# First version of a post-norm block (latent attention, then a mixed two-expert FFN) on five hand-synchronised engines

A Trainium2 kernel in raw Bass, reviewed for correctness before it was run.

## The reference

~~~python
import numpy as np
import jax
import jax.numpy as jnp
def _softmax(x, axis=-1):
    return jax.nn.softmax(x, axis=axis)
def _gelu(x):
    return jax.nn.gelu(x, approximate=True)
def _silu(x):
    return jax.nn.silu(x)
def _sigmoid(x):
    return jax.nn.sigmoid(x)
def _layernorm(x, axis=-1, eps=1e-05):
    m = jnp.mean(x, axis=axis, keepdims=True)
    v = jnp.var(x, axis=axis, keepdims=True)
    return (x - m) / jnp.sqrt(v + eps)
def _scatter_add(tgt, idx, src, axis=0):
    return tgt.at[idx].add(src)
def _segment_sum(src, seg, n):
    return jax.ops.segment_sum(src, seg, n)
kernel_name = 'mk_seq_postln_d1_jaxref_r8_aeb6fc'
def setup_inputs(seed: int=0):
    np.random.seed(seed)
    _w = jnp.asarray
    def _L0_attn_setup():
        import jax, jax.numpy as jnp
        import numpy as np
        D_MODEL, N_HEADS, N_KV, HEAD_DIM, D_LAT = (128, 8, 2, 128, 32)
        N_REP = N_HEADS // N_KV
        B, T = (2, 256)
        key = jax.random.key(seed)
        ks = jax.random.split(key, 8)
        s = lambda fan_in: 1.0 / np.sqrt(fan_in)
        return {'x': jax.random.normal(ks[0], (B, T, D_MODEL), jnp.float32), 'wq': jax.random.normal(ks[1], (D_MODEL, N_HEADS * HEAD_DIM), jnp.float32) * s(D_MODEL), 'wk_down': jax.random.normal(ks[2], (D_MODEL, N_KV * D_LAT), jnp.float32) * s(D_MODEL), 'wv_down': jax.random.normal(ks[3], (D_MODEL, N_KV * D_LAT), jnp.float32) * s(D_MODEL), 'wk_up': jax.random.normal(ks[4], (D_LAT, HEAD_DIM), jnp.float32) * s(D_LAT), 'wv_up': jax.random.normal(ks[5], (D_LAT, HEAD_DIM), jnp.float32) * s(D_LAT), 'wo': jax.random.normal(ks[6], (N_HEADS * HEAD_DIM, D_MODEL), jnp.float32) * s(N_HEADS * HEAD_DIM)}
    _L0_attn_in = _L0_attn_setup()
    def _L0_ffn_setup():
        import jax, jax.numpy as jnp
        import numpy as np
        TOP_K = 2
        EPS = 1e-05
        def layer_norm(x, g, b):
            mu = jnp.mean(x, axis=-1, keepdims=True)
            var = jnp.mean(jnp.square(x - mu), axis=-1, keepdims=True)
            return (x - mu) * jax.lax.rsqrt(var + EPS) * g + b
        key = jax.random.key(seed)
        ks = jax.random.split(key, 12)
        B, S, D, F, E = (2, 256, 128, 512, 8)
        std = 0.02
        return {'x': jax.random.normal(ks[0], (B, S, D), jnp.float32), 'g1': jnp.ones((D,), jnp.float32), 'be1': jnp.zeros((D,), jnp.float32), 'mix_w': jax.random.normal(ks[1], (D, D), jnp.float32) * std, 'mix_b': jnp.zeros((D,), jnp.float32), 'g2': jnp.ones((D,), jnp.float32), 'be2': jnp.zeros((D,), jnp.float32), 'router_w': jax.random.normal(ks[2], (D, E), jnp.float32) * std, 'w1': jax.random.normal(ks[3], (E, D, F), jnp.float32) * std, 'b1': jnp.zeros((E, F), jnp.float32), 'w2': jax.random.normal(ks[4], (E, F, D), jnp.float32) * std, 'b2': jnp.zeros((E, D), jnp.float32)}
    _L0_ffn_in = _L0_ffn_setup()
    _d = {'L0_attn_x': _L0_attn_in['x'], 'L0_attn_wq': _L0_attn_in['wq'], 'L0_attn_wk_down': _L0_attn_in['wk_down'], 'L0_attn_wv_down': _L0_attn_in['wv_down'], 'L0_attn_wk_up': _L0_attn_in['wk_up'], 'L0_attn_wv_up': _L0_attn_in['wv_up'], 'L0_attn_wo': _L0_attn_in['wo'], 'L0_ffn_g1': _L0_ffn_in['g1'], 'L0_ffn_be1': _L0_ffn_in['be1'], 'L0_ffn_mix_w': _L0_ffn_in['mix_w'], 'L0_ffn_mix_b': _L0_ffn_in['mix_b'], 'L0_ffn_g2': _L0_ffn_in['g2'], 'L0_ffn_be2': _L0_ffn_in['be2'], 'L0_ffn_router_w': _L0_ffn_in['router_w'], 'L0_ffn_w1': _L0_ffn_in['w1'], 'L0_ffn_b1': _L0_ffn_in['b1'], 'L0_ffn_w2': _L0_ffn_in['w2'], 'L0_ffn_b2': _L0_ffn_in['b2']}
    _x0 = _d['L0_attn_x']
    _d['L0_attn_x'] = jax.random.normal(jax.random.fold_in(jax.random.key(seed), 1), (32, 256, 128), dtype=_x0.dtype)
    del _x0
    return _d
def reference(L0_attn_x, L0_attn_wq, L0_attn_wk_down, L0_attn_wv_down, L0_attn_wk_up, L0_attn_wv_up, L0_attn_wo, L0_ffn_g1, L0_ffn_be1, L0_ffn_mix_w, L0_ffn_mix_b, L0_ffn_g2, L0_ffn_be2, L0_ffn_router_w, L0_ffn_w1, L0_ffn_b1, L0_ffn_w2, L0_ffn_b2):
    def _L0_attn_ref(x, wq, wk_down, wv_down, wk_up, wv_up, wo):
        import jax, jax.numpy as jnp
        import numpy as np
        D_MODEL, N_HEADS, N_KV, HEAD_DIM, D_LAT = (128, 8, 2, 128, 32)
        N_REP = N_HEADS // N_KV
        B, T = (2, 256)
        Bq, Tq, _ = x.shape
        scale = HEAD_DIM ** (-0.5)
        q = (x @ wq).reshape(Bq, Tq, N_KV, N_REP, HEAD_DIM)
        k_lat = (x @ wk_down).reshape(Bq, Tq, N_KV, D_LAT)
        v_lat = (x @ wv_down).reshape(Bq, Tq, N_KV, D_LAT)
        k = jnp.einsum('bkhl,ld->bkhd', k_lat, wk_up)
        v = jnp.einsum('bkhl,ld->bkhd', v_lat, wv_up)
        scores = jnp.einsum('bqhrd,bkhd->bhrqk', q, k) * scale
        causal = jnp.tril(jnp.ones((Tq, Tq), dtype=bool))
        scores = jnp.where(causal, scores, jnp.finfo(scores.dtype).min)
        probs = jax.nn.softmax(scores, axis=-1)
        y = jnp.einsum('bhrqk,bkhd->bqhrd', probs, v)
        y = y.reshape(Bq, Tq, N_HEADS * HEAD_DIM)
        return y @ wo
    def _L0_ffn_ref(x, g1, be1, mix_w, mix_b, g2, be2, router_w, w1, b1, w2, b2):
        import jax, jax.numpy as jnp
        import numpy as np
        TOP_K = 2
        EPS = 1e-05
        def layer_norm(x, g, b):
            mu = jnp.mean(x, axis=-1, keepdims=True)
            var = jnp.mean(jnp.square(x - mu), axis=-1, keepdims=True)
            return (x - mu) * jax.lax.rsqrt(var + EPS) * g + b
        res = x
        n = layer_norm(x, g1, be1)
        x = res + n + (n @ mix_w + mix_b)
        res = x
        n = layer_norm(x, g2, be2)
        B, S, D = n.shape
        E = w1.shape[0]
        flat = n.reshape(-1, D)
        probs = jax.nn.softmax(flat @ router_w, axis=-1)
        topw, topi = jax.lax.top_k(probs, TOP_K)
        combine = jnp.sum(jax.nn.one_hot(topi, E, dtype=flat.dtype) * topw[..., None], axis=1)
        h = jax.nn.silu(jnp.einsum('td,edf->tef', flat, w1) + b1)
        y = jnp.einsum('tef,efd->ted', h, w2) + b2
        out = jnp.einsum('te,ted->td', combine, y)
        return res + out.reshape(B, S, D)
    x = L0_attn_x
    x = _layernorm(x + _L0_attn_ref(x, L0_attn_wq, L0_attn_wk_down, L0_attn_wv_down, L0_attn_wk_up, L0_attn_wv_up, L0_attn_wo), axis=-1)
    x = _layernorm(x + _L0_ffn_ref(x, L0_ffn_g1, L0_ffn_be1, L0_ffn_mix_w, L0_ffn_mix_b, L0_ffn_g2, L0_ffn_be2, L0_ffn_router_w, L0_ffn_w1, L0_ffn_b1, L0_ffn_w2, L0_ffn_b2), axis=-1)
    return x
_drawn_inputs = setup_inputs
def setup_inputs(seed=0):
    import zlib
    import numpy as np
    out = dict(_drawn_inputs(seed))
    spreads = {'L0_ffn_g1': (1.0, 0.2),
     'L0_ffn_be1': (0.0, 0.1),
     'L0_ffn_mix_b': (0.0, 0.1),
     'L0_ffn_g2': (1.0, 0.6),
     'L0_ffn_be2': (0.0, 0.8),
     'L0_ffn_b1': (0.0, 0.8),
     'L0_ffn_b2': (0.0, 0.8)}
    factors = {'L0_ffn_router_w': 7.694, 'L0_ffn_w1': 8.0, 'L0_ffn_w2': 8.0}
    for name, (base, spread) in spreads.items():
        noise = np.random.default_rng([zlib.crc32(name.encode()), seed]).standard_normal(out[name].shape)
        drawn = base * np.exp(spread * noise) if base else spread * noise
        out[name] = jnp.asarray(drawn.astype(out[name].dtype))
    for name, factor in factors.items():
        out[name] = (out[name] * factor).astype(out[name].dtype)
    return out
~~~

## The kernel

A first version; none has passed the check yet.

The kernel runs the whole layer for 32 batches in two software-pipelined phases. Phase one folds the latent up-projections into the query and output weights, computes causal attention with float32r hi/lo splits, applies the first layer norm, the mixing step and the second inner norm, and collects router logits. Phase two routes all tokens in one pass, then streams eight experts per batch through up-projection, SiLU, down-projection and a weighted accumulation, followed by the final norm. Gains, biases and the identity residual are folded into weights at setup, and every cross-engine order is carried by counted semaphores.

~~~python
from contextlib import ExitStack
import concourse.bass as bass
from concourse import mybir
F32 = mybir.dt.float32
F32R = mybir.dt.float32r
BF16 = mybir.dt.bfloat16
ALU = mybir.AluOpType
ACT = mybir.ActivationFunctionType
AX = mybir.AxisListType
P = 128
EPS = 1e-5
MASKED = -1e30
HEADS = 8
GROUPS = 2
REP = HEADS // GROUPS
LAT = 32
EXPERTS = 8
ACT_HEADS = (0, 2, 3, 5, 6)
class Batch:
    def __init__(self, pair, off, count):
        self.pair, self.off, self.count = pair, off, count
        self.parity = off % 2
    def shift(self, d):
        return Batch(self.pair, self.off + d, self.count)
    def exists(self):
        return not isinstance(self.pair, int) or 0 <= 2 * self.pair + self.off < self.count
    def n(self, per, k=0):
        if per == 0:
            return k
        return self.pair * (2 * per) + (self.off * per + k)
    def uses(self, per=16):
        return self.pair * per + (self.off // 2 + 1) * per
def wait(eng, sem, value):
    if not isinstance(value, int) or value > 0:
        eng.wait_ge(sem, value)
def pairs_of(eng, batches, step, before=1, after=2):
    for i in range(-before, 2):
        step(Batch(0, i, batches))
    with eng.Fori(1, batches // 2 - 1) as j:
        step(Batch(j, 0, batches))
        step(Batch(j, 1, batches))
    for i in range(batches - 2, batches + after):
        step(Batch(0, i, batches))
def build(nc, x, wq, wk_down, wv_down, wk_up, wv_up, wo, g1, be1, mix_w, mix_b, g2, be2, router_w, w1, b1, w2, b2, out):
    NB, T, D = x.shape
    F = w1.shape[2]
    FT = F // P
    QT = T // P
    assert D == P and QT == 2 and NB % 2 == 0 and FT == 4
    TILES = NB * QT
    SCALE = float(P) ** -0.5
    HB = HEADS
    x_t = x.rearrange("b (t p) d -> b p t d", p=P)
    out_t = out.rearrange("b (t p) d -> b p t d", p=P)
    x2_d = nc.dram_tensor("x2_scratch", [NB, P, QT, D], F32).ap()
    z2t_d = nc.dram_tensor("z2t_scratch", [NB, P, T], F32).ap()
    with ExitStack() as ctx:
        def sb(name, shape, dt=F32):
            return ctx.enter_context(nc.sbuf_tensor(name, shape, dt))
        def sem(name):
            return ctx.enter_context(nc.semaphore(name))
        bank = [ctx.enter_context(nc.psum_tensor(f"bank{i}", [P, 512], F32)) for i in range(8)]
        SC, PT, YL, PA, PC = bank[0:2], bank[2:4], bank[4:6], bank[6], bank[7]
        ident = sb("ident", [P, P])
        ident_bf = sb("ident_bf", [P, P], BF16)
        mask_bf = sb("mask_bf", [P, P], BF16)
        half_neg = sb("half_neg", [P, QT])
        iota_down = sb("iota_down", [P, EXPERTS])
        wq_sb = sb("wq_sb", [P, HEADS, P])
        wo_sb = sb("wo_sb", [P, HEADS, P])
        wkv_sb = sb("wkv_sb", [P, 2, GROUPS, LAT])
        up_sb = sb("up_sb", [LAT, 2, P])
        vec_sb = sb("vec_sb", [36, P])
        upT = sb("upT", [P, 2, LAT])
        wqT = sb("wqT", [P, HEADS, P])
        absq = sb("absq", [P, HEADS, LAT])
        wq_hi = sb("wq_hi", [P, HEADS, 3, LAT], F32R)
        wq_lo = sb("wq_lo", [P, HEADS, 3, LAT], F32R)
        wkv_hi = sb("wkv_hi", [P, GROUPS, 4, LAT], F32R)
        wkv_lo = sb("wkv_lo", [P, GROUPS, 4, LAT], F32R)
        wvo = sb("wvo", [P, GROUPS, P])
        vecT = sb("vecT", [P, 36])
        mix_sb = sb("mix_sb", [P, P])
        mixb_bc = sb("mixb_bc", [P, P])
        m1 = sb("m1", [P, P])
        c1 = sb("c1", [P, P])
        rw_sb = sb("rw_sb", [P, EXPERTS])
        rg = sb("rg", [P, EXPERTS])
        rb = sb("rb", [P, EXPERTS])
        bcol = sb("bcol", [P, 2, P])
        w1_sb = sb("w1_sb", [P, EXPERTS, F])
        w2_sb = sb("w2_sb", [P, EXPERTS, FT, D])
        b2_bc = sb("b2_bc", [P, EXPERTS, D])
        b1T = sb("b1T", [P, EXPERTS * FT])
        xq = sb("xq", [P, 2, QT, D])
        xr = sb("xr", [P, 2, QT, D])
        xT_hi = sb("xT_hi", [P, T], F32R)
        xT_lo = sb("xT_lo", [P, T], F32R)
        qs = sb("qs", [P, 2, HEADS, T], F32R)
        ks = sb("ks", [P, 2, GROUPS, T], F32R)
        vT = sb("vT", [P, GROUPS, T])
        v_sb = sb("v_sb", [P, 2, QT, GROUPS, LAT])
        negm = sb("negm", [P, 2, QT, HEADS])
        sums = sb("sums", [P, 2, QT, HEADS])
        recips = sb("recips", [P, 2, QT, HEADS])
        recb = sb("recb", [P, QT, HEADS, LAT])
        probs = sb("probs", [P, 4, 3 * P])
        probsT = sb("probsT", [P, 4, 3 * P])
        rs_sb = sb("rs_sb", [P, GROUPS, T])
        ylT = sb("ylT", [P, GROUPS, T])
        a_sb = sb("a_sb", [P, QT, D])
        st1 = sb("st1", [P, QT, 6])
        mv1 = sb("mv1", [P, QT, 2])
        ve1 = sb("ve1", [P, QT])
        r1 = sb("r1", [P, QT])
        u1 = sb("u1", [P, 3, QT])
        rr1 = sb("rr1", [P, QT])
        x1 = sb("x1", [P, QT, D])
        x1c = sb("x1c", [P, QT, D])
        x1T = sb("x1T", [P, T])
        x2 = sb("x2", [P, 2, QT, D])
        st2 = sb("st2", [P, QT, 6])
        mv2 = sb("mv2", [P, QT, 2])
        ve2 = sb("ve2", [P, QT])
        r2 = sb("r2", [P, QT])
        z2 = sb("z2", [P, QT, D])
        z2T = sb("z2T", [P, 2, T])
        logits = sb("logits", [P, TILES, EXPERTS])
        rt = [sb(f"rt{i}", [P, TILES, EXPERTS]) for i in range(4)]
        rs1 = [sb(f"rs1_{i}", [P, TILES]) for i in range(4)]
        comb = sb("comb", [P, TILES, EXPERTS])
        zin = sb("zin", [P, 2, T])
        xin = sb("xin", [P, 2, QT, D])
        hT = sb("hT", [P, 2, FT, T])
        acc = sb("acc", [P, QT, D])
        st3 = sb("st3", [P, QT, 6])
        mv3 = sb("mv3", [P, QT, 2])
        ve3 = sb("ve3", [P, QT])
        r3 = sb("r3", [P, QT])
        o_sb = sb("o_sb", [P, 2, QT, D])
        names = ("w_in0 w_in1 w_in2 w_in3 w_in4 const_ready set_pe set_act set_dve xq_in0 xq_in1 xr_in0 xr_in1 "
                 "s1_pe s1_act s1_dve sc_done max_done exp_done pt_done pt_act pt_dve pv_done "
                 "s3_pe s3_act s3_dve s3_pool x2_out0 x2_out1 z_out0 z_out1 route_dve route_act "
                 "zin0 zin1 xin0 xin1 h_done silu_done y_done acc_done fin_dve fin_pool o_out0 o_out1").split()
        S = {n: sem(n) for n in names}
        xq_in = [S["xq_in0"], S["xq_in1"]]
        xr_in = [S["xr_in0"], S["xr_in1"]]
        x2_out = [S["x2_out0"], S["x2_out1"]]
        z_out = [S["z_out0"], S["z_out1"]]
        zin_s = [S["zin0"], S["zin1"]]
        xin_s = [S["xin0"], S["xin1"]]
        o_out = [S["o_out0"], S["o_out1"]]
        w_in = [S[f"w_in{i}"] for i in range(5)]
        const_ready, set_pe, set_act, set_dve = (S[n] for n in "const_ready set_pe set_act set_dve".split())
        s1_pe, s1_act, s1_dve = S["s1_pe"], S["s1_act"], S["s1_dve"]
        sc_done, max_done, exp_done, pt_done, pv_done = (S[n] for n in "sc_done max_done exp_done pt_done pv_done".split())
        pt_act, pt_dve = S["pt_act"], S["pt_dve"]
        s3_pe, s3_act, s3_dve, s3_pool = (S[n] for n in "s3_pe s3_act s3_dve s3_pool".split())
        route_dve, route_act = S["route_dve"], S["route_act"]
        h_done, silu_done, y_done, acc_done = (S[n] for n in "h_done silu_done y_done acc_done".split())
        fin_dve, fin_pool = S["fin_dve"], S["fin_pool"]
        NA = len(ACT_HEADS)
        ND = HEADS - NA
        S1 = 7
        PE3, ACT3, DVE3, POOL3 = 6, 3, 14, 14
        SET_DVE = 15
        def copied(eng, b, h):
            if h in ACT_HEADS:
                wait(eng, pt_act, b.n(NA, sum(k <= h for k in ACT_HEADS)))
            else:
                wait(eng, pt_dve, b.n(ND, sum(k <= h and k not in ACT_HEADS for k in range(HEADS))))
        def lag(b, h, d):
            return (b, h - d) if h >= d else (b.shift(-1), h - d + HEADS)
        block = ctx.enter_context(nc.Block())
        @block.sync
        def _(sp):
            sp.dma_start(wq_sb[:], wq.rearrange("d (h k) -> d h k", h=HEADS)).then_inc(w_in[0], 16)
            sp.dma_start(up_sb[:, 0, :], wk_up).then_inc(w_in[0], 16)
            sp.dma_start(up_sb[:, 1, :], wv_up).then_inc(w_in[0], 16)
            sp.dma_start(wkv_sb[:, 0], wk_down.rearrange("d (g l) -> d g l", g=GROUPS)).then_inc(w_in[0], 16)
            sp.dma_start(wkv_sb[:, 1], wv_down.rearrange("d (g l) -> d g l", g=GROUPS)).then_inc(w_in[0], 16)
            sp.dma_start(wo_sb[:], wo.rearrange("(h k) d -> k h d", h=HEADS)).then_inc(w_in[1], 16)
            sp.dma_start(vec_sb[0:32, :], b1.rearrange("e (f p) -> (e f) p", p=P)).then_inc(w_in[2], 16)
            for n, v in enumerate((g1, be1, g2, be2)):
                sp.dma_start(vec_sb[32 + n:33 + n, :], v.rearrange("(a d) -> a d", a=1)).then_inc(w_in[2], 16)
            sp.dma_start(mix_sb[:], mix_w).then_inc(w_in[2], 16)
            sp.dma_start(mixb_bc[:], mix_b.partition_broadcast(P)).then_inc(w_in[2], 16)
            sp.dma_start(rw_sb[:], router_w).then_inc(w_in[2], 16)
            sp.dma_start(w1_sb[:], w1.rearrange("e d f -> d e f")).then_inc(w_in[3], 16)
            sp.dma_start(w2_sb[:], w2.rearrange("e (f p) d -> p e f d", p=P)).then_inc(w_in[4], 16)
            sp.dma_start(b2_bc[:], b2.partition_broadcast(P)).then_inc(w_in[4], 16)
            def step(i):
                c, p = i.shift(1), i.shift(1).parity
                if c.exists():
                    wait(sp, s1_pe, c.n(S1, 1 - 2 * S1))
                    sp.dma_start(xq[:, p], x_t[dyn(c)]).then_inc(xq_in[p], 16)
                c, p = i, i.parity
                if c.exists():
                    wait(sp, s3_dve, c.n(DVE3, 3 - 2 * DVE3))
                    sp.dma_start(xr[:, p], x_t[dyn(c)]).then_inc(xr_in[p], 16)
                c, p = i.shift(-2), i.parity
                if c.exists():
                    wait(sp, s3_dve, c.n(DVE3, 9))
                    sp.dma_start(x2_d[dyn(c)], x2[:, p]).then_inc(x2_out[p], 16)
                    wait(sp, s3_act, c.n(ACT3, 3))
                    sp.dma_start(z2t_d[dyn(c)], z2T[:, p]).then_inc(z_out[p], 16)
            def dyn(c):
                return c.n(1)
            pairs_of(sp, NB, step)
            for p in range(2):
                sp.wait_ge(x2_out[p], 16 * NB // 2)
                sp.wait_ge(z_out[p], 16 * NB // 2)
            def step(i):
                c, p = i.shift(1), i.shift(1).parity
                if c.exists():
                    wait(sp, y_done, c.n(EXPERTS, -EXPERTS))
                    sp.dma_start(zin[:, p], z2t_d[dyn(c)]).then_inc(zin_s[p], 16)
                    wait(sp, fin_dve, c.n(6, -6))
                    sp.dma_start(xin[:, p], x2_d[dyn(c)]).then_inc(xin_s[p], 16)
                c, p = i.shift(-1), i.shift(-1).parity
                if c.exists():
                    wait(sp, fin_dve, c.n(6, 6))
                    sp.dma_start(out_t[dyn(c)], o_sb[:, p]).then_inc(o_out[p], 16)
            pairs_of(sp, NB, step, after=1)
            for p in range(2):
                sp.wait_ge(o_out[p], 16 * NB // 2)
        @block.gpsimd
        def _(pool):
            pool.memset(ident[:], 0.0).then_inc(const_ready, 1)
            pool.memset(mask_bf[:], 0.0).then_inc(const_ready, 1)
            pool.memset(half_neg[:], -0.5).then_inc(const_ready, 1)
            pool.iota(iota_down[:], pattern=[[-1, EXPERTS]], base=EXPERTS, channel_multiplier=0,
                      allow_small_or_imprecise_dtypes=True).then_inc(const_ready, 1)
            pool.wait_ge(const_ready, 4)
            pool.affine_select(out=ident[:], in_=ident[:], compare_op=ALU.not_equal, fill=1.0,
                               base=0, pattern=[[-1, P]], channel_multiplier=1).then_inc(const_ready, 1)
            pool.affine_select(out=mask_bf[:], in_=mask_bf[:], compare_op=ALU.is_ge, fill=MASKED,
                               base=0, pattern=[[-1, P]], channel_multiplier=1).then_inc(const_ready, 1)
            pool.wait_ge(const_ready, 6)
            pool.tensor_copy(ident_bf[:], ident[:]).then_inc(const_ready, 1)
            def step(i):
                c = i.shift(-1)
                if c.exists():
                    def then(ins, k):
                        ins.then_inc(s3_pool, 1)
                    wait(pool, s3_dve, c.n(DVE3, 1))
                    wait(pool, s3_pe, c.n(PE3, 1 - PE3))
                    then(pool.tensor_copy(recb[:], recips[:, c.parity].unsqueeze(3).broadcast_to([P, QT, HEADS, LAT])), 0)
                    wait(pool, s3_dve, c.n(DVE3, 7))
                    then(pool.tensor_scalar(ve1[:], mv1[:, :, 1], EPS, None, ALU.add, ALU.bypass), 1)
                    wait(pool, s3_pool, c.n(POOL3, 2))
                    then(pool.tensor_tensor(r1[:], ve1[:], half_neg[:], ALU.pow), 2)
                    wait(pool, s3_pool, c.n(POOL3, 3))
                    for t in range(QT):
                        then(pool.tensor_scalar(x1[:, t], a_sb[:, t], mv1[:, t, 0:1], r1[:, t:t + 1],
                                                ALU.subtract, ALU.mult), 3 + t)
                    wait(pool, s3_pool, c.n(POOL3, 5))
                    then(pool.tensor_tensor(x1c[:], x1[:], c1[:].unsqueeze(1).broadcast_to([P, QT, D]), ALU.add), 5)
                    then(pool.tensor_tensor(u1[:, 0], mv1[:, :, 1], r1[:], ALU.mult), 6)
                    wait(pool, s3_pool, c.n(POOL3, 7))
                    then(pool.tensor_tensor(u1[:, 1], u1[:, 0], r1[:], ALU.mult), 7)
                    wait(pool, s3_pool, c.n(POOL3, 8))
                    then(pool.tensor_scalar(u1[:, 2], u1[:, 1], EPS, None, ALU.add, ALU.bypass), 8)
                    wait(pool, s3_pool, c.n(POOL3, 9))
                    then(pool.tensor_tensor(rr1[:], u1[:, 2], half_neg[:], ALU.pow), 9)
                    wait(pool, s3_dve, c.n(DVE3, 13))
                    then(pool.tensor_scalar(ve2[:], mv2[:, :, 1], EPS, None, ALU.add, ALU.bypass), 10)
                    wait(pool, s3_pool, c.n(POOL3, 11))
                    then(pool.tensor_tensor(r2[:], ve2[:], half_neg[:], ALU.pow), 11)
                    wait(pool, s3_pool, c.n(POOL3, 12))
                    for t in range(QT):
                        then(pool.tensor_scalar(z2[:, t], x2[:, c.parity, t], mv2[:, t, 0:1], r2[:, t:t + 1],
                                                ALU.subtract, ALU.mult), 12 + t)
            pairs_of(pool, NB, step)
            def step(i):
                if i.exists():
                    wait(pool, fin_dve, i.n(6, 4))
                    pool.tensor_scalar(ve3[:], mv3[:, :, 1], EPS, None, ALU.add, ALU.bypass).then_inc(fin_pool, 1)
                    wait(pool, fin_pool, i.n(2, 1))
                    pool.tensor_tensor(r3[:], ve3[:], half_neg[:], ALU.pow).then_inc(fin_pool, 1)
            pairs_of(pool, NB, step, before=0, after=0)
        @block.tensor
        def _(pe):
            mm = nc.tensor.matmul
            tr = nc.tensor.transpose
            pe.wait_ge(w_in[0], 80)
            pe.wait_ge(const_ready, 7)
            for n in range(2):
                ins = tr(bank[0][:, n * LAT:(n + 1) * LAT], up_sb[:, n, :], ident[0:LAT, 0:LAT])
            ins.then_inc(set_pe, 1)
            for h in range(HEADS):
                ins = tr(bank[1 + h // 4][:, (h % 4) * P:(h % 4 + 1) * P], wq_sb[:, h, :], ident[:])
            ins.then_inc(set_pe, 1)
            pe.wait_ge(w_in[2], 16 * 8)
            tr(bank[3][:, 0:36], vec_sb[:], ident[0:36, 0:36]).then_inc(set_pe, 1)
            pe.wait_ge(set_act, 2)
            for h in range(HEADS):
                ins = mm(bank[4][:, h * LAT:(h + 1) * LAT], wqT[:, h, :], upT[:, 0, :], start=True, stop=True)
            ins.then_inc(set_pe, 1)
            pe.wait_ge(w_in[1], 16)
            for h in range(HEADS):
                g, r = divmod(h, REP)
                ins = mm(bank[5][LAT * r:LAT * (r + 1), g * P:(g + 1) * P], upT[:, 1, :], wo_sb[:, h, :],
                         start=True, stop=True)
            ins.then_inc(set_pe, 1)
            pe.wait_ge(set_dve, 8)
            mm(bank[6][:, 0:P], bcol[:, 0, :], mix_sb[:], start=True, stop=True)
            mm(bank[6][:, P:P + EXPERTS], bcol[:, 1, :], rw_sb[:], start=True, stop=True).then_inc(set_pe, 1)
            pe.wait_ge(w_in[3], 16)
            for e in range(EXPERTS):
                for f in range(FT):
                    ins = mm(bank[7][:, e * FT + f:e * FT + f + 1], w1_sb[:, e, f * P:(f + 1) * P], vecT[:, 35:36],
                             start=True, stop=True)
            ins.then_inc(set_pe, 1)
            pe.wait_ge(set_act, 3)
            pe.wait_ge(set_dve, SET_DVE)
            def scores(b, h):
                g, p, bk = h // REP, b.parity, SC[h % 2]
                if h == 0:
                    wait(pe, s1_dve, b.n(S1, 2))
                if h % 2 == 0:
                    wait(pe, s1_act, b.n(S1, 4 + h // 2))
                    wait(pe, s1_dve, b.n(S1, 3 + h // 2))
                wait(pe, exp_done, b.n(HB, h - 1))
                for t in range(QT):
                    mm(bk[:, t * T:(t + 1) * T], qs[0:96, p, h, t * P:(t + 1) * P], ks[0:96, p, g, :],
                       start=True, stop=False, skip_group_check=True)
                    ins = mm(bk[:, t * T + t * P:t * T + (t + 1) * P], ident_bf[:], mask_bf[:],
                             start=False, stop=True, skip_group_check=True)
                ins.then_inc(sc_done, 1)
            def transpose_probs(b, h):
                wait(pe, exp_done, b.n(HB, h + 1))
                bb, hh = lag(b, h, 2)
                copied(pe, bb, hh)
                for n in range(3):
                    ins = tr(PT[h % 2][:, n * P:(n + 1) * P], probs[:, h % 4, (0, 1, 2)[n] * P:((0, 1, 2)[n] + 1) * P],
                             ident[:])
                ins.then_inc(pt_done, 1)
            def values(b, h):
                g, r = divmod(h, REP)
                p = b.parity
                copied(pe, b, h)
                if h == 0:
                    wait(pe, s1_dve, b.n(S1, 7))
                    wait(pe, s3_dve, b.n(DVE3, 2 - 2 * DVE3))
                o = YL[p][LAT * r:LAT * (r + 1), :]
                pt = probsT[:, h % 4, :]
                mm(o[:, g * T:(g + 1) * T], v_sb[:, p, 0, g, :], pt[:, 0:T], start=True, stop=False,
                   skip_group_check=True)
                mm(o[:, g * T + P:(g + 1) * T], v_sb[:, p, 1, g, :], pt[:, T:T + P], start=False, stop=True,
                   skip_group_check=True).then_inc(pv_done, 1)
            def s1(c, h):
                if not c.exists() or h > 6:
                    return
                p = c.parity
                if h == 0:
                    wait(pe, s1_dve, c.n(S1))
                    wait(pe, xq_in[p], c.uses())
                    for t in range(QT):
                        ins = tr(PA[:, t * P:(t + 1) * P], xq[:, p, t], ident[:])
                elif h == 6:
                    wait(pe, s1_act, c.n(S1, 7))
                    wait(pe, s1_dve, c.n(S1, 6))
                    for t in range(QT):
                        for g in range(GROUPS):
                            k = (t * GROUPS + g) * LAT
                            ins = tr(PA[:, k:k + LAT], vT[96:128, g, t * P:(t + 1) * P], ident[96:128, 96:128])
                else:
                    hi, lo = (wkv_hi, wkv_lo) if h == 1 else (wq_hi, wq_lo)
                    rows = 4 * LAT if h == 1 else 3 * LAT
                    wait(pe, s1_act, c.n(S1, 1 if h == 1 else h + 1))
                    wait(pe, s1_dve, c.n(S1, h))
                    for n in range(2):
                        j = n if h == 1 else 2 * (h - 2) + n
                        o = PA[0:rows, n * T:(n + 1) * T]
                        w_hi, w_lo = (w[:, j].rearrange("p r l -> p (r l)") for w in (hi, lo))
                        mm(o, w_hi, xT_hi[:], start=True, stop=False)
                        mm(o, w_hi, xT_lo[:], start=False, stop=False)
                        ins = mm(o, w_lo, xT_hi[:], start=False, stop=True)
                ins.then_inc(s1_pe, 1)
            def s3(b, h):
                c = b.shift(-2) if h <= 2 else b.shift(-1)
                if not c.exists():
                    return
                p = c.parity
                if h == 3:
                    wait(pe, s3_pool, c.n(POOL3, 1))
                    wait(pe, s3_dve, c.n(DVE3))
                    for g in range(GROUPS):
                        for t in range(QT):
                            ins = tr(PC[:, (g * QT + t) * P:(g * QT + t + 1) * P],
                                     recb[:, t, g * REP:(g + 1) * REP].rearrange("p h l -> p (h l)"),
                                     ident[:])
                elif h == 4:
                    wait(pe, s3_dve, c.n(DVE3, 2))
                    for t in range(QT):
                        for g in range(GROUPS):
                            ins = mm(PC[:, t * P:(t + 1) * P], ylT[:, g, t * P:(t + 1) * P], wvo[:, g, :],
                                     start=g == 0, stop=g == GROUPS - 1)
                elif h == 6:
                    wait(pe, s3_pool, c.n(POOL3, 5))
                    for t in range(QT):
                        ins = tr(PC[:, t * P:(t + 1) * P], x1[:, t], ident[:])
                elif h == 7:
                    wait(pe, s3_act, c.n(ACT3, 2))
                    for t in range(QT):
                        ins = mm(PC[:, t * P:(t + 1) * P], x1T[:, t * P:(t + 1) * P], m1[:], start=True, stop=True)
                elif h == 1:
                    wait(pe, s3_pool, c.n(POOL3, 14))
                    for t in range(QT):
                        ins = tr(PC[:, t * P:(t + 1) * P], z2[:, t], ident[:])
                elif h == 2:
                    wait(pe, s3_act, c.n(ACT3, 3))
                    for t in range(QT):
                        ins = mm(PC[:, t * EXPERTS:(t + 1) * EXPERTS], z2T[:, p, t * P:(t + 1) * P], rg[:],
                                 start=True, stop=True)
                else:
                    return
                ins.then_inc(s3_pe, 1)
            def step(b):
                for h in range(HEADS):
                    if b.exists():
                        scores(b, h)
                    bb, hh = lag(b, h, 2)
                    if bb.exists():
                        transpose_probs(bb, hh)
                    bb, hh = lag(b, h, 3)
                    if bb.exists():
                        values(bb, hh)
                    s1(b.shift(1), h)
                    s3(b, h)
            pairs_of(pe, NB, step)
            pe.wait_ge(route_dve, 1)
            pe.wait_ge(w_in[4], 32)
            pe.wait_ge(s3_dve, DVE3 * NB)
            def up(b, e):
                p = b.parity
                if e == 0:
                    wait(pe, zin_s[p], b.uses())
                for f in range(FT):
                    if f % 2 == 0:
                        wait(pe, silu_done, b.n(EXPERTS * FT, FT * (e - 2) + f + 2))
                    o = bank[2 * (e % 2) + f // 2]
                    mm(o[:, (f % 2) * T:(f % 2 + 1) * T], w1_sb[:, e, f * P:(f + 1) * P], zin[:, p],
                       start=True, stop=True).then_inc(h_done, 1)
            def down(b, e):
                wait(pe, acc_done, b.n(4 * EXPERTS, 4 * (e - 1)))
                wait(pe, silu_done, b.n(EXPERTS * FT, FT * (e + 1)))
                for t in range(QT):
                    for f in range(FT):
                        ins = mm(bank[4 + e % 2][:, t * P:(t + 1) * P], hT[:, e % 2, f, t * P:(t + 1) * P],
                                 w2_sb[:, e, f, :], start=f == 0, stop=f == FT - 1)
                ins.then_inc(y_done, 1)
            def step(b):
                for e in range(EXPERTS):
                    if b.exists():
                        up(b, e)
                    bb, ee = lag(b, e, 1)
                    if bb.exists():
                        down(bb, ee)
                    if not b.exists():
                        return
            pairs_of(pe, NB, step, before=0, after=1)
        @block.scalar
        def _(act):
            cp = nc.scalar.copy
            act.wait_ge(set_pe, 1)
            cp(upT[:].rearrange("p n l -> p (n l)"), bank[0][:, 0:2 * LAT]).then_inc(set_act, 1)
            act.wait_ge(set_pe, 2)
            cp(wqT[:, 0:4].rearrange("p h k -> p (h k)"), bank[1][:])
            cp(wqT[:, 4:8].rearrange("p h k -> p (h k)"), bank[2][:]).then_inc(set_act, 1)
            act.wait_ge(set_pe, 5)
            cp(wvo[:].rearrange("p g k -> p (g k)"), bank[5][:, 0:2 * P]).then_inc(set_act, 1)
            act.wait_ge(set_dve, SET_DVE)
            def exps(b, h):
                p, bk = b.parity, SC[h % 2]
                wait(act, max_done, b.n(HB, h + 1))
                wait(act, pt_done, b.n(HB, h - 3))
                for t in range(QT):
                    ins = nc.scalar.activation(probs[:, h % 4, t * P:(t + 1 + t) * P], bk[:, t * T:t * T + (t + 1) * P],
                                               ACT.Exp, bias=negm[:, p, t, h:h + 1], accum_out=sums[:, p, t, h:h + 1])
                ins.then_inc(exp_done, 1)
            def copy_probs(b, h):
                if h in ACT_HEADS:
                    wait(act, pt_done, b.n(HB, h + 1))
                    wait(act, pv_done, b.n(HB, h - 3))
                    cp(probsT[:, h % 4, :], PT[h % 2][:, 0:3 * P]).then_inc(pt_act, 1)
            def s1(c, h):
                if not c.exists() or h > 5:
                    return
                p = c.parity
                wait(act, s1_pe, c.n(S1, h + 1))
                if h == 0:
                    cp(xT_hi[:], PA[:, 0:T]).then_inc(s1_act, 1)
                elif h == 1:
                    cp(ks[0:96, p].rearrange("p g t -> p (g t)"), PA[0:96, :]).then_inc(s1_act, 1)
                    cp(vT[96:128].rearrange("p g t -> p (g t)"), PA[96:128, :]).then_inc(s1_act, 1)
                else:
                    j = 2 * (h - 2)
                    cp(qs[0:96, p, j:j + 2].rearrange("p h t -> p (h t)"), PA[0:96, :]).then_inc(s1_act, 1)
            def s3(b, h):
                c = b.shift(-2) if h <= 2 else b.shift(-1)
                if not c.exists():
                    return
                if h == 3:
                    wait(act, s3_pe, c.n(PE3, 1))
                    cp(rs_sb[:].rearrange("p g t -> p (g t)"), PC[:, :]).then_inc(s3_act, 1)
                elif h == 6:
                    wait(act, s3_pe, c.n(PE3, 3))
                    cp(x1T[:], PC[:, 0:T]).then_inc(s3_act, 1)
                elif h == 1:
                    wait(act, s3_pe, c.n(PE3, 5))
                    wait(act, z_out[c.parity], c.uses() - 16 if not isinstance(c.pair, int) else c.uses() - 16)
                    cp(z2T[:, c.parity], PC[:, 0:T]).then_inc(s3_act, 1)
            def step(b):
                for h in range(HEADS):
                    if b.exists():
                        exps(b, h)
                    s1(b.shift(1), h)
                    bb, hh = lag(b, h, 2)
                    if bb.exists():
                        copy_probs(bb, hh)
                    s3(b, h)
            pairs_of(act, NB, step)
            act.wait_ge(route_dve, 2)
            nc.scalar.activation(rt[1][:], rt[0][:], ACT.Exp).then_inc(route_act, 1)
            def step(b):
                for e in range(EXPERTS):
                    for f in range(FT):
                        wait(act, h_done, b.n(EXPERTS * FT, e * FT + f + 1))
                        if f == 0:
                            wait(act, y_done, b.n(EXPERTS, e - 1))
                        k = e * FT + f
                        nc.scalar.activation(hT[:, e % 2, f, :], bank[2 * (e % 2) + f // 2][:, (f % 2) * T:(f % 2 + 1) * T],
                                             ACT.Silu, bias=b1T[:, k:k + 1]).then_inc(silu_done, 1)
            pairs_of(act, NB, step, before=0, after=0)
        @block.vector
        def _(dve):
            v = nc.vector
            links = [0]
            def link(ins):
                links[0] += 1
                ins.then_inc(set_dve, 1)
                dve.wait_ge(set_dve, links[0])
            dve.wait_ge(set_pe, 3)
            link(v.tensor_copy(vecT[:], bank[3][:, 0:36]))
            link(v.tensor_tensor(mix_sb[:], mix_sb[:], ident[:], ALU.add))
            link(v.tensor_scalar(m1[:], mix_sb[:], vecT[:, 32:33], None, ALU.mult))
            link(v.tensor_scalar(rg[:], rw_sb[:], vecT[:, 34:35], None, ALU.mult))
            link(v.memset(bcol[:], 1.0))
            link(v.tensor_scalar(bcol[:, 0, :], bcol[:, 0, :], vecT[:, 33:34], None, ALU.mult))
            link(v.tensor_scalar(bcol[:, 1, :], bcol[:, 1, :], vecT[:, 35:36], None, ALU.mult))
            link(v.tensor_copy(wkv_hi[:, :, 0:3, :], wkv_sb[:, 0].unsqueeze(2).broadcast_to([P, GROUPS, 3, LAT])))
            v.tensor_copy(wkv_hi[:, :, 3, :], wkv_sb[:, 1])
            link(v.tensor_tensor(wkv_lo[:, :, 0:3, :], wkv_sb[:, 0].unsqueeze(2).broadcast_to([P, GROUPS, 3, LAT]),
                                 wkv_hi[:, :, 0:3, :], ALU.subtract))
            link(v.tensor_tensor(wkv_lo[:, :, 3, :], wkv_sb[:, 1], wkv_hi[:, :, 3, :], ALU.subtract))
            dve.wait_ge(set_pe, 4)
            link(v.tensor_scalar(absq[:].rearrange("p h l -> p (h l)"), bank[4][:, 0:HEADS * LAT], SCALE, None, ALU.mult))
            link(v.tensor_copy(wq_hi[:], absq[:].unsqueeze(2).broadcast_to([P, HEADS, 3, LAT])))
            link(v.tensor_tensor(wq_lo[:], absq[:].unsqueeze(2).broadcast_to([P, HEADS, 3, LAT]), wq_hi[:], ALU.subtract))
            dve.wait_ge(set_pe, 6)
            v.tensor_tensor(c1[:], bank[6][:, 0:P], mixb_bc[:], ALU.add)
            link(v.tensor_copy(rb[:], bank[6][:, P:P + EXPERTS]))
            dve.wait_ge(set_pe, 7)
            v.tensor_tensor(b1T[:], bank[7][:, 0:32], vecT[:, 0:32], ALU.add)
            link(v.tensor_scalar(w1_sb[:], w1_sb[:], vecT[:, 34:35], None, ALU.mult))
            assert links[0] == SET_DVE, links[0]
            def maxes(b, h):
                p, bk = b.parity, SC[h % 2]
                wait(dve, sc_done, b.n(HB, h + 1))
                for t in range(QT):
                    ins = v.tensor_reduce(negm[:, p, t, h:h + 1], bk[:, t * T:t * T + (t + 1) * P], axis=AX.X,
                                          op=ALU.max, negate=True)
                ins.then_inc(max_done, 1)
            def copy_probs(b, h):
                if h not in ACT_HEADS:
                    wait(dve, pt_done, b.n(HB, h + 1))
                    wait(dve, pv_done, b.n(HB, h - 3))
                    v.tensor_copy(probsT[:, h % 4, :], PT[h % 2][:, 0:3 * P]).then_inc(pt_dve, 1)
            def s1(c, h):
                if not c.exists() or h > 6:
                    return
                p = c.parity
                if h == 0:
                    wait(dve, s1_act, c.n(S1, 1))
                    ins = v.tensor_tensor(xT_lo[:], PA[:, 0:T], xT_hi[:], ALU.subtract)
                elif h == 1:
                    wait(dve, s1_act, c.n(S1, 3))
                    k = ks[64:96, p].rearrange("p g t -> p (g t)")
                    ins = v.tensor_tensor(k, PA[64:96, :], k, ALU.subtract)
                elif h == 6:
                    wait(dve, s1_pe, c.n(S1, 7))
                    ins = v.tensor_copy(v_sb[:, p].rearrange("p t g l -> p (t g l)"), PA[:, 0:QT * GROUPS * LAT])
                else:
                    wait(dve, s1_act, c.n(S1, h + 2))
                    j = 2 * (h - 2)
                    q = qs[32:64, p, j:j + 2].rearrange("p h t -> p (h t)")
                    ins = v.tensor_tensor(q, PA[32:64, :], q, ALU.subtract)
                ins.then_inc(s1_dve, 1)
            def s3(b, h):
                c = b.shift(-2) if h <= 2 else b.shift(-1)
                if not c.exists():
                    return
                p = c.parity
                def done(ins):
                    ins.then_inc(s3_dve, 1)
                def stats(src, st, mv, first):
                    wait(dve, s3_dve, c.n(DVE3, first))
                    for t in range(QT):
                        done(v.bn_stats(st[:, t], src[:, t]))
                    wait(dve, s3_dve, c.n(DVE3, first + 2))
                    for t in range(QT):
                        done(v.bn_aggr(mv[:, t], st[:, t]))
                if h == 3:
                    wait(dve, exp_done, c.n(HB, HEADS))
                    done(v.reciprocal(recips[:, p], sums[:, p]))
                elif h == 4:
                    wait(dve, s3_act, c.n(ACT3, 1))
                    wait(dve, pv_done, c.n(HB, HEADS))
                    done(v.tensor_tensor(ylT[:].rearrange("p g t -> p (g t)"), YL[p][:, :],
                                         rs_sb[:].rearrange("p g t -> p (g t)"), ALU.mult))
                elif h == 5:
                    wait(dve, s3_pe, c.n(PE3, 2))
                    wait(dve, xr_in[p], c.uses())
                    done(v.tensor_tensor(a_sb[:], PC[:, 0:T].rearrange("p (t d) -> p t d", t=QT), xr[:, p], ALU.add))
                    stats(a_sb, st1, mv1, 3)
                elif h == 0:
                    wait(dve, s3_pe, c.n(PE3, 4))
                    wait(dve, s3_pool, c.n(POOL3, 10))
                    wait(dve, x2_out[p], c.uses() - 16)
                    for t in range(QT):
                        done(v.scalar_tensor_tensor(x2[:, p, t], PC[:, t * P:(t + 1) * P], rr1[:, t:t + 1],
                                                    x1c[:, t], ALU.mult, ALU.add))
                    stats(x2[:, p], st2, mv2, 9)
                elif h == 2:
                    wait(dve, s3_pe, c.n(PE3, 6))
                    tile = c.n(QT)
                    done(v.tensor_tensor(logits[:, bass.ds(tile, QT), :],
                                         PC[:, 0:QT * EXPERTS].rearrange("p (t e) -> p t e", t=QT),
                                         rb[:].unsqueeze(1).broadcast_to([P, QT, EXPERTS]), ALU.add))
            def step(b):
                for h in range(HEADS):
                    if b.exists():
                        maxes(b, h)
                    s1(b.shift(1), h)
                    bb, hh = lag(b, h, 2)
                    if bb.exists():
                        copy_probs(bb, hh)
                    s3(b, h)
            pairs_of(dve, NB, step)
            routed = [0]
            def route(ins):
                routed[0] += 1
                ins.then_inc(route_dve, 1)
                dve.wait_ge(route_dve, routed[0])
            full = [P, TILES, EXPERTS]
            down8 = iota_down[:].unsqueeze(1).broadcast_to(full)
            over = lambda t: t[:].unsqueeze(2).broadcast_to(full)
            dve.wait_ge(s3_dve, DVE3 * NB)
            route(v.tensor_reduce(rs1[0][:], logits[:], axis=AX.X, op=ALU.max))
            route(v.tensor_tensor(rt[0][:], logits[:], over(rs1[0]), ALU.subtract))
            dve.wait_ge(route_act, 1)
            route(v.tensor_reduce(rs1[1][:], rt[1][:], axis=AX.X, op=ALU.add))
            route(v.reciprocal(rs1[2][:], rs1[1][:]))
            route(v.tensor_tensor(rt[1][:], rt[1][:], over(rs1[2]), ALU.mult))
            for n in range(2):
                route(v.tensor_reduce(rs1[0][:], rt[1][:], axis=AX.X, op=ALU.max))
                route(v.tensor_tensor(rt[0][:], rt[1][:], over(rs1[0]), ALU.is_equal))
                route(v.tensor_tensor(rt[0][:], rt[0][:], down8, ALU.mult))
                route(v.tensor_reduce(rs1[3][:], rt[0][:], axis=AX.X, op=ALU.max))
                route(v.tensor_tensor(rt[2 + n][:], down8, over(rs1[3]), ALU.is_equal))
                if n == 0:
                    route(v.tensor_tensor(comb[:], rt[2][:], over(rs1[0]), ALU.mult))
                    route(v.scalar_tensor_tensor(rt[1][:], rt[2][:], -2.0, rt[1][:], ALU.mult, ALU.add))
                else:
                    route(v.tensor_tensor(rt[3][:], rt[3][:], over(rs1[0]), ALU.mult))
                    route(v.tensor_tensor(comb[:], comb[:], rt[3][:], ALU.add))
            dve.wait_ge(w_in[4], 32)
            def step(b):
                if not b.exists():
                    return
                p = b.parity
                for e in range(EXPERTS):
                    for half in range(2):
                        if half:
                            wait(dve, y_done, b.n(EXPERTS, e + 1))
                        elif e == 0:
                            wait(dve, xin_s[p], b.uses())
                            wait(dve, fin_dve, b.n(6))
                        wait(dve, acc_done, b.n(4 * EXPERTS, 4 * e + 2 * half))
                        for t in range(QT):
                            weight = comb[:, bass.ds(b.n(QT, t), 1), e]
                            src = bank[4 + e % 2][:, t * P:(t + 1) * P] if half else b2_bc[:, e, :]
                            base = xin[:, p, t] if e == 0 and not half else acc[:, t]
                            v.scalar_tensor_tensor(acc[:, t], src, weight, base, ALU.mult, ALU.add).then_inc(acc_done, 1)
                wait(dve, acc_done, b.n(4 * EXPERTS, 4 * EXPERTS))
                for t in range(QT):
                    v.bn_stats(st3[:, t], acc[:, t]).then_inc(fin_dve, 1)
                wait(dve, fin_dve, b.n(6, 2))
                for t in range(QT):
                    v.bn_aggr(mv3[:, t], st3[:, t]).then_inc(fin_dve, 1)
                wait(dve, fin_pool, b.n(2, 2))
                wait(dve, o_out[p], b.uses() - 16)
                for t in range(QT):
                    v.tensor_scalar(o_sb[:, p, t], acc[:, t], mv3[:, t, 0:1], r3[:, t:t + 1],
                                    ALU.subtract, ALU.mult).then_inc(fin_dve, 1)
            pairs_of(dve, NB, step, before=0, after=0)
_INS = ['L0_attn_x', 'L0_attn_wq', 'L0_attn_wk_down', 'L0_attn_wv_down', 'L0_attn_wk_up', 'L0_attn_wv_up', 'L0_attn_wo',
        'L0_ffn_g1', 'L0_ffn_be1', 'L0_ffn_mix_w', 'L0_ffn_mix_b', 'L0_ffn_g2', 'L0_ffn_be2', 'L0_ffn_router_w',
        'L0_ffn_w1', 'L0_ffn_b1', 'L0_ffn_w2', 'L0_ffn_b2']
def kernel(**inputs):
    import numpy as np
    import concourse.bacc as bacc
    from concourse.bass_utils import run_bass_kernel_spmd
    nc = bacc.Bacc("TRN2", target_bir_lowering=False, num_devices=1)
    arrays, args = {}, []
    for name in _INS:
        a = np.ascontiguousarray(inputs[name])
        arrays[f"in_{name}"] = a
        args.append(nc.dram_tensor(f"in_{name}", a.shape, mybir.dt.from_np(a.dtype), kind="ExternalInput").ap())
    shape = inputs["L0_attn_x"].shape
    args.append(nc.dram_tensor("out_0", shape, F32, kind="ExternalOutput").ap())
    build(nc, *args)
    r = run_bass_kernel_spmd(nc, [arrays], core_ids=[0])
    return r.results[0]["out_0"]
~~~

## The check

The check is the build for the chip, then a run in the instruction-level simulator with its race detector on. The run must end, and the outputs must be finite and agree with the reference within bounds. The ways it can end:

A. it passes
B. a data race: two accesses to the same memory (SBUF, PSUM or DRAM) that nothing orders, a PSUM bank conflict among them
C. a semaphore race: a wait that different increments can meet, or an increment or clear that is not ordered with a wait and can change what the wait sees
D. deadlock or hang: instructions wait on each other for ever, whether the build finds the cycle, the simulator stops, or the run times out
E. NaN or inf turns up in an output or on the way
F. wrong values: finite, but they differ from the reference by more than the check allows
G. a read of memory that was never written or still holds another tile's data, or an access out of bounds
H. the build refuses the kernel: no space, an operand or instruction that the hardware rules do not allow, or a check of the builder such as low-precision accumulation
I. the chip stops the program with an error

## The review, before the run

**Space and setup.** SBUF use is roughly 149 KiB per partition, and the eight PSUM tensors fill the eight banks exactly. The setup counts close: `const_ready` 7, `set_pe` 7, `set_act` 3, `set_dve` 15, and `w_in` 80/16/128/16/32. The raw `w1_sb` is read by PE before DVE scales it, because DVE waits for `set_pe` 7.

**Trip counts.** `pairs_of` covers batches -1..1, then 2..29 in the loop, then 30 onwards. Parities and `uses()` agree with the double buffers. DMA semaphores are split by parity, and each reuse waits on the previous consumer.

**Phase one, checked safe.**
- PA: ACT gives 7 increments per batch, DVE 7 and PE 7. Each PE rewrite waits for both readers.
- SC: `exp_done` at `h - 1` frees the bank last used by head h-2. DVE maxes precede ACT exps.
- PT, `probs` and `probsT`: the lag-2 and lag-4 waits match the two PT banks and the four slots.
- YL: the next write to a parity waits for `s3_dve` op 2 of batch c-2.
- PC: the chain of 6 PE, 3 ACT, 14 DVE and 14 Pool steps alternates strictly. WAR on `mv1` and `a_sb` is covered by DVE op 8 waiting on `s3_pool` 10.
- No wait cycle was found between the engines' step orders.
- PSUM flags: the mask matmul adds onto columns just written, and `values` heads of one quadrant run one after another.

**Phase two, banks 0–3: least trusted place.** `up` puts two f-chunks in one bank: `o = bank[2 * (e % 2) + f // 2]`, columns `(f % 2) * T`. PE waits only `if f % 2 == 0`, yet every matmul does `.then_inc(h_done, 1)`.

ACT waits for `e * FT + f + 1`. For b=0, e=0, f=0 that is `h_done >= 1`, so it reads `bank[0][:, 0:256]` at once. PE meanwhile runs f=1 into `bank[0][:, 256:512]`. Nothing orders that write with that read.

The columns are disjoint, but the bank and all four quadrants are the same. The Trainium skill's "PSUM — Partial Sum Buffer" says a TensorE write and a ScalarE access in one bank and quadrant collide even at disjoint columns. The `f + 2` wait on `silu_done` protects only the next reuse of the bank. The same overlap recurs for f=2/f=3 and for every expert. Releasing ACT after the odd chunk would close it.

The other phase-two buffers check out. `down` increments once, after both tiles, into `bank[4 + e % 2]`, and `acc_done` at `4 * (e - 1)` frees that bank. `hT` is freed by `y_done` at `e - 1`. `acc`, `mv3`, `r3` and `o_sb` have their waits.

**Values.** There is a second, independent fault. The reference ends with `_layernorm(x + _L0_ffn_ref(x, ...))`, and `_L0_ffn_ref` already returns `res + out`. The sum is therefore x1 + x2 + out.

The kernel forms `x2 = PC * rr1 + x1c`, which is x1 + n + n@mix + mix_b. It stores that and starts `acc` from `xin`, which is x2 alone. `x1` feeds only `x1c` and the transpose, so the outer residual is never added. `out` is of order one with the enlarged w1, w2 and b2, so the final norm cannot hide the loss. Even with the bank fixed, the comparison should fail.

The rest of the algebra holds: `rr1` from v·r1²+eps, `m1` = g1·(I+mix), `b1T` with be2@w1, first-index tie-breaking in the top two, and the causal mask orientation.

**Build risks.** Pool `pow`, operands starting at partition 96, and a dynamically indexed scalar `comb[:, bass.ds(...), e]` are plausible but unproven here.

The bank overlap is met during the run, before any output is compared. If the detector judges PSUM by bytes only, the missing residual shows instead.

Chances: A 1%, B 49%, C 2%, D 3%, E 1%, F 35%, G 2%, H 6%, I 1%.

Forecast: B

## The result

The version failed with a data race.

~~~text
PsumBankConflict: PSUM bank conflict (core 0): Activation READ(bank0) and the earlier PE WRITE(bank0) both use PSUM bank 0, partitions 0-31, and nothing orders them: the earlier instruction is PE instruction #4031 and engine Activation is only synchronized with PE instructions through #4030. Two engines may not access one 2048-byte PSUM bank within the same 32-partition quadrant at the same time, reads included and whether or not their bytes overlap (here partitions 0-127 on PE and 0-127 on Activation): the bank is one single-ported RAM per partition and the hardware does not arbitrate. On trn2 the NEFF runs to completion and NRT reports TRAINIUM_NC_ERROR_TYPE_PSUM_COLLISION (NRT_EXEC_COMPLETED_WITH_ERR, code 1004), a colliding read can return corrupted data and a colliding Activation or DVE write is mostly dropped; measured for every pairing of a PE write, an Activation read or write and a DVE read or write in one block, clean across quadrants and across banks. Order the two with a semaphore wait, or put them on different banks. (neuron-cc's scheduler fences such pairs, in a pass concourse does not run; Tile serializes the accesses to each PSUM bank.)
Prior Instruction I-1851 :  PE Matmult out=[dt.float32@bank0_set+256:[[512, 128], [1, 256]]] in=[dt.float32@zin_set:[[512, 128], [1, 256]], dt.float32@w1_sb_set+128:[[4096, 128], [1, 128]]] start_tensor_calc=True stop_tensor_calc=True tile_size=(128, 128) tile_position=(0, 0)  update:S[h_done]++1
Current Instruction I-3195 : ACT Activation wait:S[h_done]>=1 out=[dt.float32@hT_set:[[2048, 128], [1, 256]]] in=[dt.float32@bank0_set:[[512, 128], [1, 256]], dt.float32@b1T_set:[[32, 128], [1, 1]], 1, 0] func=ActivationFunctionType.Silu  update:S[silu_done]++1
~~~

## The repair

A later version passed the same check. Against the failing version:

~~~diff
--- before.py
+++ after.py
@@ -33,6 +33,10 @@
 def wait(eng, sem, value):
     if not isinstance(value, int) or value > 0:
         eng.wait_ge(sem, value)
+def wait_apart(eng, sem, value, apart):
+    if not isinstance(value, int) or value > 0:
+        eng.wait_ge(sem, value)
+        eng.sem_inc(apart)
 def pairs_of(eng, batches, step, before=1, after=2):
     for i in range(-before, 2):
         step(Batch(0, i, batches))
@@ -119,6 +123,7 @@
         x1c = sb("x1c", [P, QT, D])
         x1T = sb("x1T", [P, T])
         x2 = sb("x2", [P, 2, QT, D])
+        x12 = sb("x12", [P, 2, QT, D])
         st2 = sb("st2", [P, QT, 6])
         mv2 = sb("mv2", [P, QT, 2])
         ve2 = sb("ve2", [P, QT])
@@ -141,7 +146,7 @@
         names = ("w_in0 w_in1 w_in2 w_in3 w_in4 const_ready set_pe set_act set_dve xq_in0 xq_in1 xr_in0 xr_in1 "
                  "s1_pe s1_act s1_dve sc_done max_done exp_done pt_done pt_act pt_dve pv_done "
                  "s3_pe s3_act s3_dve s3_pool x2_out0 x2_out1 z_out0 z_out1 route_dve route_act "
-                 "zin0 zin1 xin0 xin1 h_done silu_done y_done acc_done fin_dve fin_pool o_out0 o_out1").split()
+                 "apart_pool apart_pe apart_dve zin0 zin1 xin0 xin1 h_done silu_done y_done acc_done fin_dve fin_pool o_out0 o_out1").split()
         S = {n: sem(n) for n in names}
         xq_in = [S["xq_in0"], S["xq_in1"]]
         xr_in = [S["xr_in0"], S["xr_in1"]]
@@ -162,7 +167,7 @@
         NA = len(ACT_HEADS)
         ND = HEADS - NA
         S1 = 7
-        PE3, ACT3, DVE3, POOL3 = 6, 3, 14, 14
+        PE3, ACT3, DVE3, POOL3 = 6, 3, 14, 15
         SET_DVE = 15
         def copied(eng, b, h):
             if h in ACT_HEADS:
@@ -200,8 +205,8 @@
                     sp.dma_start(xr[:, p], x_t[dyn(c)]).then_inc(xr_in[p], 16)
                 c, p = i.shift(-2), i.parity
                 if c.exists():
-                    wait(sp, s3_dve, c.n(DVE3, 9))
-                    sp.dma_start(x2_d[dyn(c)], x2[:, p]).then_inc(x2_out[p], 16)
+                    wait(sp, s3_pool, c.n(POOL3, 15))
+                    sp.dma_start(x2_d[dyn(c)], x12[:, p]).then_inc(x2_out[p], 16)
                     wait(sp, s3_act, c.n(ACT3, 3))
                     sp.dma_start(z2t_d[dyn(c)], z2T[:, p]).then_inc(z_out[p], 16)
             def dyn(c):
@@ -238,6 +243,8 @@
                                base=0, pattern=[[-1, P]], channel_multiplier=1).then_inc(const_ready, 1)
             pool.wait_ge(const_ready, 6)
             pool.tensor_copy(ident_bf[:], ident[:]).then_inc(const_ready, 1)
+            def wait(eng, sem, value):
+                wait_apart(eng, sem, value, S["apart_pool"])
             def step(i):
                 c = i.shift(-1)
                 if c.exists():
@@ -271,6 +278,8 @@
                     for t in range(QT):
                         then(pool.tensor_scalar(z2[:, t], x2[:, c.parity, t], mv2[:, t, 0:1], r2[:, t:t + 1],
                                                 ALU.subtract, ALU.mult), 12 + t)
+                    wait(pool, x2_out[c.parity], c.uses() - 16)
+                    then(pool.tensor_tensor(x12[:, c.parity], x1[:], x2[:, c.parity], ALU.add), 15)
             pairs_of(pool, NB, step)
             def step(i):
                 if i.exists():
@@ -360,7 +369,7 @@
                         ins = tr(PA[:, t * P:(t + 1) * P], xq[:, p, t], ident[:])
                 elif h == 6:
                     wait(pe, s1_act, c.n(S1, 7))
-                    wait(pe, s1_dve, c.n(S1, 6))
+                    wait_apart(pe, s1_dve, c.n(S1, 6), S["apart_pe"])
                     for t in range(QT):
                         for g in range(GROUPS):
                             k = (t * GROUPS + g) * LAT
@@ -441,8 +450,10 @@
                     if f % 2 == 0:
                         wait(pe, silu_done, b.n(EXPERTS * FT, FT * (e - 2) + f + 2))
                     o = bank[2 * (e % 2) + f // 2]
-                    mm(o[:, (f % 2) * T:(f % 2 + 1) * T], w1_sb[:, e, f * P:(f + 1) * P], zin[:, p],
-                       start=True, stop=True).then_inc(h_done, 1)
+                    ins = mm(o[:, (f % 2) * T:(f % 2 + 1) * T], w1_sb[:, e, f * P:(f + 1) * P], zin[:, p],
+                             start=True, stop=True)
+                    if f % 2:
+                        ins.then_inc(h_done, 1)
             def down(b, e):
                 wait(pe, acc_done, b.n(4 * EXPERTS, 4 * (e - 1)))
                 wait(pe, silu_done, b.n(EXPERTS * FT, FT * (e + 1)))
@@ -527,7 +538,8 @@
             def step(b):
                 for e in range(EXPERTS):
                     for f in range(FT):
-                        wait(act, h_done, b.n(EXPERTS * FT, e * FT + f + 1))
+                        if f % 2 == 0:
+                            wait(act, h_done, b.n(EXPERTS * FT // 2, (e * FT + f) // 2 + 1))
                         if f == 0:
                             wait(act, y_done, b.n(EXPERTS, e - 1))
                         k = e * FT + f
@@ -609,7 +621,7 @@
                     wait(dve, s3_dve, c.n(DVE3, first))
                     for t in range(QT):
                         done(v.bn_stats(st[:, t], src[:, t]))
-                    wait(dve, s3_dve, c.n(DVE3, first + 2))
+                    wait_apart(dve, s3_dve, c.n(DVE3, first + 2), S["apart_dve"])
                     for t in range(QT):
                         done(v.bn_aggr(mv[:, t], st[:, t]))
                 if h == 3:
@@ -628,7 +640,7 @@
                 elif h == 0:
                     wait(dve, s3_pe, c.n(PE3, 4))
                     wait(dve, s3_pool, c.n(POOL3, 10))
-                    wait(dve, x2_out[p], c.uses() - 16)
+                    wait(dve, s3_pool, c.n(POOL3, 15 - POOL3))
                     for t in range(QT):
                         done(v.scalar_tensor_tensor(x2[:, p, t], PC[:, t * P:(t + 1) * P], rr1[:, t:t + 1],
                                                     x1c[:, t], ALU.mult, ALU.add))
@@ -697,7 +709,7 @@
                 wait(dve, acc_done, b.n(4 * EXPERTS, 4 * EXPERTS))
                 for t in range(QT):
                     v.bn_stats(st3[:, t], acc[:, t]).then_inc(fin_dve, 1)
-                wait(dve, fin_dve, b.n(6, 2))
+                wait_apart(dve, fin_dve, b.n(6, 2), S["apart_dve"])
                 for t in range(QT):
                     v.bn_aggr(mv3[:, t], st3[:, t]).then_inc(fin_dve, 1)
                 wait(dve, fin_pool, b.n(2, 2))
~~~

## Which parts matter

Each of these was run through the same check:

- the repair without its part at lines 612 to 700 (from `wait(dve, s3_dve, c.n(DVE3, first + 2))`) of the failing version: passed the check
- only the part of the repair at lines 144 to 165 (from `"zin0 zin1 xin0 xin1 h_done silu_done y_done acc_done fin_dve fin_pool`) of the failing version: deadlocked ("DeadlockException: Deadlock detected! / simulate(): machine quiescent with 9 timeline(s) still parked — deadlock: /   core 0 I-1115: parked on SemWait { wait: SyncWait { sync_type: semaphore, id: 126, ant_name: Some("s3_pool"), wait_mode: sem_ge_reg, wait_value: None, wait_reg: Some("PE_tmp_1111") }, receive_overhead_ns: 12 }")
- only the part of the repair at lines 444 to 530 (from `mm(o[:, (f % 2) * T:(f % 2 + 1) * T], w1_sb[:, e, f * P:(f + 1) * P], `) of the failing version: gave wrong values ("output 0 (32, 256, 128): relative error 1.560e-01 (under 2e-2 is asked for); farthest at (13, 104, 14): -2.1275362968444824 for -1.2243224382400513")
- the repair without its part at lines 203 to 241 (from `wait(sp, s3_dve, c.n(DVE3, 9))`) of the failing version: failed with a data race ("RaceCondition: Single-core race (core 0) / WRITE(x2) without proper synchronization with prior op READ(x2) that updates x2_out0 to 240, but this WRITE only waited on x2_out0 >= 224. The prior op is SDMA packets on HWDGE queue of SP (qSPDynamicHW) engines 0,1,2,3,4,5,6,7,8,9,10,11,12,13,14,15 (#136 on engine 0). / Prior Instruction I-153 :  SP DMACopy wait:S[s3_dve]>=401 out=[dt.float32@x2_scratch_set+917504:[[256, 128], [1, 256]]] in=[dt.float32@x2_set:[[512, 128], [1, 256]]] queue=qSPDynamicHW mode=Copy oob_is_err=True cce_op=AluOpType.bypass single_pac")
- the repair without its part at lines 274 to 363 (from `pairs_of(pool, NB, step)`) of the failing version: read memory that it had not written, or went out of bounds ("RuntimeError: Attempt to read data for sbuf tensor x12 (id: 64) accessed memory that's uninitialized")
- only the part of the repair at lines 36 to 122 (from `def pairs_of(eng, batches, step, before=1, after=2):`) of the failing version: failed with a data race, as before

## Why

**The fault.** In `up`, two chunks of one expert share a PSUM bank: `o = bank[2 * (e % 2) + f // 2]`, with columns `(f % 2) * T`. Each matmul still carries its own `.then_inc(h_done, 1)`, and ScalarE releases itself per chunk with `wait(act, h_done, b.n(EXPERTS * FT, e * FT + f + 1))`.

**How the message arises.** For batch 0, e=0, f=0 the wait value is 1. That is the tool's `wait:S[h_done]>=1`, writing `hT_set` at offset 0 and reading `bank0_set` at offset 0. The f=0 matmul raises `h_done` to 1, so the Silu may start.

The next PE instruction is f=1. It reads `w1_sb_set+128` (0 · 512 + 1 · 128) and writes `bank0_set+256`. Before f=1, PE has no wait, because its `silu_done` wait sits under `if f % 2 == 0`.

This fits the report: ScalarE is synchronised with PE through #4030, and the conflicting write is #4031. The columns do not overlap, but the bank and all four quadrants are the same, and the checker orders accesses by bank and quadrant. By the code, f=2 and f=3 in the next bank repeat the pattern, as does every later expert. The run stopped at the first report.

**What removes it.** In the repair, only the odd chunk increments `h_done`. ScalarE waits at even f for `b.n(EXPERTS * FT // 2, (e * FT + f) // 2 + 1)`, which is 16 increments a batch on both sides. ScalarE now reads a bank only after both matmuls into it are done. PE's existing wait for `FT * (e - 2) + f + 2` keeps the next write to that bank behind both reads. This is a cure: the order is real and the checker is not bypassed.

The run with only this part (lines 444 to 530) reported no conflict and reached the comparison, where it gave wrong values at relative error 1.560e-01.

**The second fault.** The reference normalises `x + _L0_ffn_ref(x, ...)`, and that function already returns `res + out`. The failing version stores x2 alone and starts `acc` from it, so x1 is missing once.

The repair adds a Pool step that writes `x12` as x1 + x2. `POOL3` becomes 15, SP stores `x12` behind `s3_pool`, and reuse of `x12` waits on `x2_out`. These lines belong together:
- `POOL3` at 15 with only 14 increments deadlocked. By the counts, PE parks in batch 1: `wait(pe, s3_pool, c.n(POOL3, 1))` wants 15 + 1 = 16 when 14 + 1 = 15 have been made. Only Pool increments `s3_pool`, and Pool's next step waits for op 7 of `s3_dve`, which needs that PE step. The wait register in the message, `PE_tmp_1111`, fits this.
- Without the SP change (and Pool's `wait` wrapper, dropped with it), the old store of `x2` raced with DVE's rewrite.
- Without the Pool add (and PE's `wait_apart` call, dropped with it), `x12` was read unwritten.

**What has nothing to do with it.** The repair without lines 612 to 700 passed. That drops the two `wait_apart` calls on DVE and the replacement of DVE's `x2_out` wait. The new DVE wait, `c.n(POOL3, 15 - POOL3)`, is in any case below the `c.n(POOL3, 10)` just before it.

The `wait_apart` calls on Pool and PE were never dropped alone. The lines 444 to 530 run had none of them and ended without a race report. Nothing in the diff waits on an `apart_` semaphore, so their purpose is not settled.

The full repair minus all `wait_apart` lines was not run. Nor was the `x12` change without the `h_done` change.

## On a chip

Harm is likely on a chip whenever the Silu read of a bank overlaps PE's write of the other half. The Trainium skill, "PSUM — Partial Sum Buffer", reports for such pairs, disjoint columns included, that the run completes with status 1004 and that colliding reads mostly return wrong data. That page and the tool message support this; this kernel was not run on a chip.

## The review in hindsight

The review named the fault and the letter. The deciding step was setting the granularity of the increments against the granularity of the bank: "PE waits only `if f % 2 == 0`, yet every matmul does `.then_inc(h_done, 1)`." It then worked the first trip with `h_done >= 1` and the f=1 write to `bank[0][:, 256:512]`, which is the pair the tool printed. Its proposed fix, releasing ScalarE after the odd chunk, is the one the repair uses.

It also read the last lines of the reference against `acc` starting from `xin` and found the missing x1. The run with only the bank fix confirmed that something beyond the race made the values wrong, and the `x12` change is what the passing version adds for it. Putting the race first was right, since the conflict stops the run before any comparison. The build risks it listed did not materialise: the build went through.

## What to carry to other kernels

When several matmuls fill one PSUM bank, check that the reader's wait is met only after the last of them, and that the next write to the bank waits for the last read. A reader released after the first one can meet the next write in the same bank and quadrant, even at disjoint columns. After such a race is fixed, expect the next fault behind it: here the outputs were then wrong, because a residual in the outer call of the reference was missing. When a step is added to a counted chain, change the count, the increment and every consumer together; three runs with only some of these gave a deadlock, a race and an unwritten read.
